# A change to a kernel

A Trainium2 kernel in raw Bass. Each change is traced through the code before it is run; then its result is given, and at the end why.

## The inputs

The reference program's inputs, by name, type and shape:

~~~text
x: float32 [32, 100, 512]
ctx_512: float32 [32, 361, 128]
L0_attn_wq: float32 [512, 16, 128]
L0_attn_wk: float32 [512, 16, 128]
L0_attn_wv: float32 [512, 16, 128]
L0_attn_wo: float32 [16, 128, 512]
L0_attn_q_scale: float32 [128]
L0_attn_k_scale: float32 [128]
L0_xattn_Wq: float32 [512, 512]
L0_xattn_Wkv_expand: float32 [1024, 128]
L0_xattn_Wout: float32 [512, 512]
L0_ffn_Wg: float32 [1408, 512]
L0_ffn_Wu: float32 [1408, 512]
L0_ffn_Wd: float32 [512, 1408]
L0_ffn_Wr: float32 [8, 512]
L0_ffn_Ag: float32 [8, 16, 512]
L0_ffn_Bg: float32 [8, 1408, 16]
L0_ffn_Au: float32 [8, 16, 512]
L0_ffn_Bu: float32 [8, 1408, 16]
L0_ffn_Ad: float32 [8, 16, 1408]
L0_ffn_Bd: float32 [8, 512, 16]
~~~

## The kernel

This version passes the check below. Parts that the changes do not touch are left out, as marked.

~~~python
from contextlib import ExitStack
import numpy as np
import concourse.bass as bass
from concourse import mybir
ALU = mybir.AluOpType
ACT = mybir.ActivationFunctionType
AX = mybir.AxisListType
F32 = mybir.dt.float32
F16 = mybir.dt.float16
BF16 = mybir.dt.bfloat16
P = 128
S = 100
E = 512
# ... lines 14 to 16 left out
HG = 4
NHG = H // HG
GB = 5
TILES = 25
# ... lines 21 to 23 left out
ROWS = 112
# ... lines 25 to 42 left out
def first_use(u):
    hg, t = divmod(u, TILES)
    return hg * 32 + max(0, -(-(t * P - (S - 1)) // S))
def projected_at(n):
    return [u for u in range(NHG * TILES) if first_use(u) - AHEAD == n]
def projected_step(u):
    return first_use(u) - AHEAD
def valued_at(n):
    return [u for u in range(NHG * TILES) if first_use(u) - 1 == n]
def summed_at(n):
    return [hg * TILES + t for hg in range(NHG) for t in range(TILES)
            if hg * 32 + (t * P + P - 1) // S + 2 == n]
# ... lines 55 to 58 left out
def decoder_layer(nc, x, wq, wk, wv, wo, q_scale, k_scale, ctxT_in, cwq, cwkv_in, cwo, wg, wu, wd,
                  ag, au, ad, bg, bu, bd, wr, x1, out):
    NB = x.shape[0] // S
# ... lines 62 to 64 left out
    STEPS, ALL = NHG * NB, NHG * TILES
    assert NB * S == TILES * P and NB == 32
    with ExitStack() as ctx:
# ... lines 68 to 71 left out
        mem = sb("mem", [P, MEM], F32)
# ... lines 73 to 99 left out
        xT_hi, xT_lo = cut([KC, TILES * P], F16), cut([KC, TILES * P], F16)
# ... lines 101 to 162 left out
        xr = cut([3, E])
# ... lines 164 to 168 left out
        pT = cut([2, 2 * HG, ROWS], F16)
# ... lines 170 to 196 left out
        names = ("ident0 ident half scales qks wld0 wld1 whi wlo xin0 xin1 xin2 bst mv var rstd xn lnT xhi "
                 "xlo qp kp sqq sqk ss ms rr qf khi klo qhi qlo qkT0 qkT1 vp ve vb0 vb1 s mx exp den rden "
                 "norm phi plo pz pT0 pT1 vlo o ohi olo w xr0 xr1 xr2 add st0 st1 st2")
        s = {n: sem("s_" + n) for n in names.split()}
        names = ("wld0 wld1 whi wlo wkv mask rank y yn_in ctx out bst mv var rstd yn lnT lnhi lnlo "
                 "qp qpe ck cke v ve sc mx sub exp den rden norm pT pTe pv ohi olo w x2 "
                 "rl top rexp chain spread mT mTe a am ahi alo base gb sg0 ub lora gs us sgs "
                 "h hhi hlo ad dt dsum dhi dlo yp add moved")
        c = {n: sem("c_" + n) for n in names.split()}
        block = ctx.enter_context(nc.Block())
        FIRST_STEP = projected_step(0) - 4
        def turned_tile(n):
            return [u for u in projected_at(n + 1) if u < TILES]
        def normed_tile(n):
            return [u for u in projected_at(n + 2) if u < TILES]
        def loaded_tile(n):
            return [u for u in projected_at(n + 4) if u < TILES]
        UNITS = []
        for n in range(FIRST_STEP, STEPS):
# ... lines 216 to 225 left out
        def load_step(piece):
            return ((FIRST_STEP, FIRST_STEP, -4, -2)[piece] if piece < 4
# ... lines 228 to 232 left out
        def turn_slots(u):
            return [u % SLOTS] + ([SLOTS] if u % SLOTS == 0 and u % TILES else [])
        def turned(u):
            return 16 * sum(len(turn_slots(k)) for k in range(u % 2, u + 1, 2))
        def value_runs(u):
            hg, t = divmod(u, TILES)
# ... lines 239 to 245 left out
        def stored(w):
            return 16 * (w // 3 + 1)
# ... lines 248 to 268 left out
        for nb in (GB, REST):
            n = (OUT_PIECES - sum(OUT_AFTER)) // (nb + 1) // 6
            OUT_AT[nb] = [[0, 0, 0, 0, 6 * n]] + [[n, n, n, n, 2 * n]] * (nb - 1) + [[n, n, n, 0, 3 * n]]
            assert sum(map(sum, OUT_AT[nb])) + sum(OUT_AFTER) == OUT_PIECES
        def out_tiles_at(b, nb, last_nb):
            done = [sum(map(sum, OUT_AT[nb][:n])) // (FC + 1) for n in (max(b - 1, 0), b)]
            return range(*done) if last_nb else range(0)
        QP_BANKS = (0, 1, 4, 5)
        def early_tiles(nb):
            nt, tm = tiles_of(nb)
            return [t for t in range(nt) if -(-(t + 1) * tm // S) <= nb - 1]
        w_src = [w.rearrange("(c p) n -> p c n", p=P) for w in (wq, wk, wv)]
        wo_src = wo.rearrange("(h d) n -> d h n", d=D)
        def piece_src(k):
            hg, m = divmod(k, 4)
            return (w_src[m][:, :, hg * 512:(hg + 1) * 512] if m < 3
                    else wo_src[:, hg * HG:(hg + 1) * HG, :])
        def piece(k, hi):
            hg, m = divmod(k, 4)
            qkv_hi, qkv_lo, out_hi, out_lo = w_a[hg % 2]
            if m < 3:
                return (qkv_hi if hi else qkv_lo)[:, :, m, :]
            return (out_hi if hi else out_lo)[:, :, :]
        B_PIECES = []
        def flat(ap):
            return ap if len(ap.shape) == 2 else ap.rearrange("p a b -> p (a b)")
        def add_piece(src, chunks, width, *parts):
            B_PIECES.append((src, chunks, width, parts))
        def add_pieces(hi, lo, src, chunks, width):
            step = max(1, 2048 // width)
            src = src.rearrange("(c p) n -> p c n", p=P)
            for a in range(0, chunks, step):
                b = min(chunks, a + step)
                add_piece(src[:, a:b, :], b - a, width,
                          (flat(hi)[:, a * width:b * width], flat(lo)[:, a * width:b * width],
                           0, (b - a) * width))
        for args in ((cwq_hi, cwq_lo, cwq, KC, E), (cwo_hi, cwo_lo, cwo, KC, E),
                     (wr_hi, wr_lo, wr, KC, NE), (ag_hi, ag_lo, ag, KC, P),
                     (au_hi, au_lo, au, KC, P), (ad_hi, ad_lo, ad, FC, P),
                     (bu_hi, bu_lo, bu, 1, F)):
            add_pieces(*args)
        for hi, lo, w in ((wg_hi, wg_lo, wg), (wu_hi, wu_lo, wu)):
            for e in range(KC):
                add_piece(w.rearrange("(c p) n -> p c n", p=P)[:, e:e + 1, :], 1, F,
                          (hi[e], lo[e], 0, F))
        add_piece(bg.rearrange("(c p) n -> p c n", p=P), 1, F,
                  (xT_hi[:, 0:3, 2 * F:], xT_lo[:, 0:3, 2 * F:], 0, 9 * P),
                  (xT_hi[:, 3, 2 * F:2 * F + 2 * P], xT_lo[:, 3, 2 * F:2 * F + 2 * P], 9 * P, F))
        add_pieces(bd_hi, bd_lo, bd, 1, E)
        add_pieces(wd_hi, wd_lo, wd, FC, E)
        assert len(B_PIECES) == 20
        B_FIRST = 6
        B_IN_A = len(B_SPLIT)
        def beside_first(b):
            return range(len(B_PIECES))[B_IN_A + 2 * b:B_IN_A + 2 * b + 2]
        LINKS = 18
        @block.sync
        def _(sp):
            def rows_of(dram, t0, nb):
                nt, tm = tiles_of(nb)
                return dram[bass.ds(t0, nt * tm), :].rearrange("(t p) e -> p t e", p=tm)
            def keys_of(b0, nb, skip=0):
                return ctxT_in[skip:, :, 0:S][bass.ds(b0, nb), :, :].rearrange("b l k -> l b k")
            def load_rows(buffer, src, nb, signal):
                nt, tm = tiles_of(nb)
                sp.dma_start(buffer[0:tm, 0:nt, :], src).then_inc(c[signal], 16)
            def load_keys(src, nb):
                sp.dma_start(ctxT[:, 0:nb * S].rearrange("l (b k) -> l b k", b=nb),
                             src).then_inc(c["ctx"], 16)
            def load_piece_b(n):
                src, chunks, width, _ = B_PIECES[n]
                if before_b(n) >= 0:
                    sp.wait_ge(c["wlo"], before_b(n) + 1)
                sp.dma_start(stage_b[:, slot_b(n), 0:chunks * width].rearrange(
                    "p (c n) -> p c n", c=chunks), src).then_inc(c[f"wld{slot_b(n)}"], 16)
            def load_piece(k):
                if k >= 2:
                    sp.wait_ge(s["wlo"], k - 1)
                sp.dma_start(stages[:, k % 2, :, :], piece_src(k)).then_inc(s[f"wld{k % 2}"], 16)
            def load_x(u):
# ... lines 349 to 366 stand in the diff
                    sp.wait_ge(s["s"], hg * NB + (t * P + P - 1) // S + 1)
                if u >= 2:
                    sp.wait_ge(s[f"qkT{u % 2}"], turned(u - 2))
                sp.wait_ge(s["klo"], u + 1)
                sp.wait_ge(s["qlo"], u + 1)
                for slot in turn_slots(u):
                    sp.dma_start_transpose(qkT[:, :, slot * P:(slot + 1) * P], split[:, u % 2, :]
                                           ).then_inc(s[f"qkT{u % 2}"], 16)
            def place_values(u):
                sp.wait_ge(s["vlo"], u + 1)
                if u >= 2:
                    sp.wait_ge(s[f"vb{u % 2}"], placed(u - 2))
                for n, row, to, count in value_runs(u):
                    if n >= 3:
                        sp.wait_ge(s["o"], n - 2)
                    sp.dma_start(v[to:to + count, n % 3, :, :], vt[row:row + count, u % 2, :, :]
                                 ).then_inc(s[f"vb{u % 2}"], 16)
            def turn_probs(n):
                sp.wait_ge(s["plo"], n + 1)
                if n >= 2:
                    sp.wait_ge(s["o"], n - 1)
                sp.dma_start_transpose(pT[:, n % 2, :, :],
                                       p_split[0:ROWS, n % 2, :, :, :].rearrange("p a h k -> p (a h k)")
                                       ).then_inc(s[f"pT{n % 2}"], 16)
# ... lines 391 to 403 stand in the diff
                    load_piece(k)
                if n == FIRST_STEP + 1:
                    for m, scale in enumerate((q_scale, k_scale)):
                        sp.dma_start(qf[:, m, :], scale.rearrange("d o -> o d").to_broadcast([P, D])
                                     ).then_inc(s["scales"], 16)
                for k in b_pieces_loaded(n):
                    if k == 0:
                        sp.wait_ge(s["w"], 3 * TILES)
                        sp.dma_start(cwkv[:, :], cwkv_in).then_inc(c["wkv"], 16)
                    load_piece_b(k)
                if n == B_ROWS:
                    sp.wait_ge(s["wlo"], 4 * NHG)
                    for w in range(3 * TILES, 3 * TILES + NT):
                        sp.wait_ge(s[f"st{w % 3}"], stored(w))
                    load_rows(yn, rows_of(x1, 0, GB), GB, "yn_in")
                    load_keys(keys_of(0, GB), GB)
                if 0 <= n + 1 < STEPS:
                    turn_probs(n + 1)
                for u in projected_at(n - 1):
                    turn_tile(u)
            def layer(g, nb, nxt):
                nt, tm = tiles_of(nb)
                t0 = sp.snap(g * GS) if nxt == GB else g * GS
                b0 = sp.snap(g * GB) if nxt == GB else g * GB
                if nxt:
                    ahead, keys = rows_of(x1[GS:, :], t0, nxt), keys_of(b0, nxt, GB)
                    sp.wait_ge(c["v"], g * GB + nb)
                    load_keys(keys, nxt)
                    sp.wait_ge(c["moved"], g + 1)
                    sp.wait_ge(c["yn"], g * 2 * NT + 2 * nt)
                    load_rows(yn, ahead, nxt, "yn_in")
                    sp.wait_ge(c["lnT"], (g + 1) * 2 * NT + tiles_of(nxt)[0])
                    load_rows(yn, ahead, nxt, "y")
# ... lines 437 to 442 stand in the diff
            load_rows(yn, rows_of(x1, 0, GB), GB, "y")
            for w in range(ALL - 3, ALL):
                sp.wait_ge(s[f"st{w % 3}"], stored(w))
            over_groups(sp, layer)
            sp.wait_ge(c["out"], 16 * (FULL + (REST > 0)))
        @block.gpsimd
        def _(pool):
            pool.memset(half[:, :], -0.5).then_inc(s["half"], 1)
            pool.memset(ident[:, :], 0.0).then_inc(s["ident0"], 1)
            pool.wait_ge(s["ident0"], 1)
            pool.affine_select(out=ident[:, :], in_=ident[:, :], compare_op=ALU.not_equal, fill=1.0,
                               base=0, pattern=[[-1, P]], channel_multiplier=1).then_inc(s["ident"], 1)
            pool.wait_ge(s["half"], 1)
            pool.memset(one[:, :], 1.0).then_inc(c["mask"], 1)
            pool.memset(ident16[:, :], 0.0).then_inc(c["mask"], 1)
            pool.memset(mask[:, :, :], 0.0).then_inc(c["mask"], 1)
            pool.wait_ge(c["mask"], 3)
            pool.affine_select(out=ident16[:, :], in_=ident16[:, :], compare_op=ALU.not_equal,
                               fill=1.0, base=0, pattern=[[-1, P]],
                               channel_multiplier=1).then_inc(c["mask"], 1)
            pool.affine_select(out=mask[0:S, :, :], in_=mask[0:S, :, :], compare_op=ALU.is_ge,
                               fill=-1e30, base=0, pattern=[[0, HG], [-1, S]],
                               channel_multiplier=1).then_inc(c["mask"], 1)
            def ln_power(u):
                pool.wait_ge(s["var"], u + 1)
                pool.tensor_tensor(rstd[:, u % 2:u % 2 + 1], var[:, :], half[:, 0:1],
                                   ALU.pow).then_inc(s["rstd"], 1)
            def rms_power(u):
                pool.wait_ge(s["ms"], u + 1)
                pool.tensor_tensor(rr[:, u % 2, :], ms[:, u % 2, :], half[:, 0:2 * HG],
                                   ALU.pow).then_inc(s["rr"], 1)
            def norm(n):
                pool.wait_ge(s["rden"], n + 1)
                pool.tensor_tensor(probs[0:S, :, :], probs[0:S, :, :],
                                   rden[0:S, :].unsqueeze(2).to_broadcast([S, HG, S]),
                                   ALU.mult).then_inc(s["norm"], 1)
            def probs_lo(n):
                pool.wait_ge(s["phi"], n + 1)
                pool.tensor_tensor(p_split[0:S, n % 2, 1, :, 0:S], probs[0:S, :, :],
                                   p_split[0:S, n % 2, 0, :, 0:S], ALU.subtract).then_inc(s["plo"], 1)
            def power(a, b, tm, count):
# ... lines 484 to 491 stand in the diff
                    ln_power(u)
# ... lines 493 to 498 stand in the diff
            for e in range(NE):
                pool.memset(rank[:, :, e:e + 1], float(NE - e)).then_inc(c["rank"], 1)
            def layer(g, nb, nxt):
                gs = nb * S
                for j in range(FC):
                    for i in range(3):
                        if i == 0:
                            pool.wait_ge(c["sg0"], g * FC + j + 1)
                            pool.wait_ge(c["ub"], g * FC + j + 1)
                        else:
                            pool.wait_ge(c["sgs"], g * 2 * FC + 2 * j + i)
                            pool.wait_ge(c["us"], g * 2 * FC + 2 * j + i)
                        if j:
                            pool.wait_ge(c["hlo"], g * 3 * FC + 3 * (j - 1) + i + 1)
                        pool.tensor_tensor(hh[:, i, 0:gs], gate[:, i, 0:gs],
                                           ub[:, 0:gs] if i == 0 else up[:, i - 1, 0:gs],
                                           ALU.mult).then_inc(c["h"], 1)
                    if nxt and j == LN_STATS_CHUNK:
                        nt, tm = tiles_of(nxt)
                        power(0, nt, tm, (g + 1) * (NT + 1) + 1)
                if nxt:
                    cross_attention(g + 1, nxt, nb)
            def cross_attention(g, nb, last_nb):
                nt, tm = tiles_of(nb)
                for b in range(nb):
                    for i in range(4):
                        pool.wait_ge(c["rden"], g * 4 * GB + 4 * b + i + 1)
                        pool.tensor_tensor(cprobs[0:S, i, :, :], cprobs[0:S, i, :, :],
                                           crden[0:S, i, :].unsqueeze(2).to_broadcast([S, HG, S]),
                                           ALU.mult).then_inc(c["norm"], 1)
                for t in range(nt):
                    power(t, t + 1, tm, g * (NT + 1) + t + 2)
                if last_nb:
                    pool.wait_ge(c["out"], g * 16)
                pool.wait_ge(c["x2"], g * NT + nt)
                pool.tensor_tensor(y[0:tm, 0:nt, :], yn[0:tm, 0:nt, :],
                                   one[0:tm, :].unsqueeze(2).to_broadcast([tm, nt, E]),
                                   ALU.mult).then_inc(c["moved"], 1)
            cross_attention(0, GB, 0)
            over_groups(pool, layer)
        @block.scalar
        def _(act):
            def split_hi(k):
                act.wait_ge(s[f"wld{k % 2}"], 16 * (k // 2 + 1))
                if k >= 8:
                    act.wait_ge(s["w"], TILES * (k // 4 - 1))
                act.activation(piece(k, True), stages[:, k % 2, :, :], ACT.Copy,
                               scale=W_SCALE).then_inc(s["whi"], 1)
            def split_b_hi(n):
                _, _, _, parts = B_PIECES[n]
                act.wait_ge(c[f"wld{slot_b(n)}"], 16 * fills_b(n))
                if n < 6:
                    act.wait_ge(s["w"], 3 * TILES)
                elif n == 6:
                    act.wait_ge(s["wlo"], 4 * NHG)
                elif n < 11:
                    act.wait_ge(s["vp"], 3 * TILES + F // P)
                    act.wait_ge(s["kp"], 3 * TILES + F // P)
                elif n < 15:
                    act.wait_ge(s["vp"], 3 * TILES + 2 * F // P)
                    act.wait_ge(s["kp"], 3 * TILES + 2 * F // P)
                elif n == 15:
                    act.wait_ge(s["vp"], ALL)
                    act.wait_ge(s["kp"], ALL)
                else:
                    act.wait_ge(s["w"], ALL)
                for hi, _, a, b in parts:
                    src = stage_b[:, slot_b(n), a:b]
                    if len(hi.shape) == 3:
                        src = src.rearrange("p (c n) -> p c n", c=hi.shape[1])
                    op = act.activation(hi, src, ACT.Copy, scale=W_SCALE)
                op.then_inc(c["whi"], 1)
            def rows_hi(u):
                act.wait_ge(s["lnT"], u + 1)
                act.activation(xT_hi[:, :, u * P:(u + 1) * P],
                               bank("rows", u).rearrange("p (c t) -> p c t", c=KC),
                               ACT.Copy).then_inc(s["xhi"], 1)
            def squares(u):
                for m, kind in enumerate(("q", "k")):
                    act.wait_ge(s[kind + "p"], u + 1)
                    if u or m:
                        act.wait_ge(s["ss"], 2 * u + m)
                    act.activation(sq[:, :, :], bank(kind, u).rearrange("p (h d) -> p h d", d=D),
                                   ACT.Square).then_inc(s["sq" + kind], 1)
            def split_qk(u):
                part = split[:, u % 2, :].rearrange("p (m a h d) -> p m a h d", m=2, a=2, h=HG)
                act.wait_ge(s["rr"], u + 1)
                if u >= 2:
                    act.wait_ge(s[f"qkT{u % 2}"], turned(u - 2))
                for h in range(HG):
                    act.activation(part[:, 1, 0, h, :], bank("k", u)[:, h * D:(h + 1) * D], ACT.Copy,
                                   scale=rr[:, u % 2, HG + h:HG + h + 1]).then_inc(s["khi"], 1)
                act.wait_ge(s["qf"], u + 1)
                act.activation(part[:, 0, 0, :, :], qf[:, :, :], ACT.Copy).then_inc(s["qhi"], 1)
            def exponentials(n):
                act.wait_ge(s["mx"], n + 1)
                if n:
                    act.wait_ge(s["plo"], n)
                for h in range(HG):
                    op = act.activation(probs[0:S, h, :], ps_s[0:S, h * S:(h + 1) * S], ACT.Exp,
                                        bias=mx[0:S, h:h + 1], accum_out=den[0:S, h:h + 1])
                op.then_inc(s["exp"], 1)
            def probs_hi(n):
                act.wait_ge(s["norm"], n + 1)
                if n == 0:
                    act.wait_ge(s["pz"], 1)
                if n >= 2:
                    act.wait_ge(s[f"pT{n % 2}"], 16 * (n // 2))
                act.activation(p_split[0:S, n % 2, 0, :, 0:S], probs[0:S, :, :],
                               ACT.Copy).then_inc(s["phi"], 1)
            def take_v(u):
                act.wait_ge(s["vp"], u + 1)
                if u >= 2:
                    act.wait_ge(s[f"vb{u % 2}"], placed(u - 2))
                act.activation(vt[:, u % 2, 0, :], ps_v[:, :], ACT.Copy,
                               scale=V_SCALE / (X_SCALE * W_SCALE)).then_inc(s["ve"], 1)
            def take_o_hi(n):
                act.wait_ge(s["o"], n + 1)
                old = n * S + S - 1 - ORING
                if old >= 0:
                    act.wait_ge(s["w"], old // P + 1)
# ... lines 620 to 624 left out
            for n in range(FIRST_STEP, STEPS + 2):
                if 0 <= n - 2 < STEPS:
                    take_o_hi(n - 2)
                if 0 <= n + 1 < STEPS:
# ... lines 629 to 635 left out
                if 0 <= n + 1 < STEPS:
# ... lines 637 to 648 left out
            def cross_attention(g, nb, last_nb):
# ... lines 650 to 666 left out
                for b in range(nb + 1):
                    for i in range(4):
                        if b:
                            r = 4 * (b - 1) + i
                            act.wait_ge(c["pT"], g * 4 * GB + r + 1)
# ... lines 672 to 741 left out
        def _(dve):
# ... lines 743 to 747 left out
            def split_b_lo(n):
                _, _, _, parts = B_PIECES[n]
                dve.wait_ge(c["whi"], n + 1)
                for hi, lo, a, b in parts:
                    src = stage_b[:, slot_b(n), a:b]
                    if len(hi.shape) == 3:
                        src = src.rearrange("p (c n) -> p c n", c=hi.shape[1])
                    op = dve.scalar_tensor_tensor(out=lo, in0=src, scalar=W_SCALE, in1=hi,
                                                  op0=ALU.mult, op1=ALU.subtract)
                op.then_inc(c["wlo"], 1)
            def ln_stats(u):
# ... lines 759 to 765 left out
                dve.tensor_scalar(var[:, :], mv[:, u % 2, 1:2], 1e-5, 1 / X_SCALE ** 2, ALU.add,
# ... lines 767 to 778 left out
            def sum_squares(u, m):
                i = u % 2
                dve.wait_ge(s["sq" + "qk"[m]], u + 1)
                dve.tensor_reduce(ss[:, i, m * HG:(m + 1) * HG], sq[:, :, :], AX.X,
                                  ALU.add).then_inc(s["ss"], 1)
            def mean_square(u):
                i = u % 2
                dve.wait_ge(s["ss"], 2 * u + 2)
                dve.tensor_scalar(ms[:, i, :], ss[:, i, :], 1.0 / D,
                                  1e-6 * (X_SCALE * W_SCALE) ** 2, ALU.mult,
                                  ALU.add).then_inc(s["ms"], 1)
# ... lines 790 to 835 left out
            def add_wo(w):
                dve.wait_ge(s["w"], w + 1)
                dve.wait_ge(s[f"xr{w % 3}"], 16 * (w // 3 + 1))
                dve.scalar_tensor_tensor(out=xr[:, w % 3, :], in0=ps_w[:, :],
                                         scalar=1.0 / (V_SCALE * W_SCALE), in1=xr[:, w % 3, :],
                                         op0=ALU.mult, op1=ALU.add).then_inc(s["add"], 1)
            def row_stats(count, a, b, tm):
# ... lines 843 to 850 left out
                dve.tensor_scalar(var[0:tm, a:b], mv[0:tm, a:b, 1], 1e-5, 1 / X_SCALE ** 2,
                                  ALU.add, ALU.mult).then_inc(c["var"], 1)
# ... lines 853 to 870 left out
            for n in range(FIRST_STEP, STEPS + 3):
                for w in summed_at(n - 1):
                    add_wo(w)
                if 0 <= n + 1 < STEPS:
                    largest_scores(n + 1)
                if 0 <= n - 2 < STEPS:
# ... lines 877 to 887 left out
                if 0 <= n + 1 < STEPS:
# ... lines 889 to 909 left out
            def add_out(g, t, tm):
# ... lines 911 to 913 left out
                dve.scalar_tensor_tensor(out=y[0:tm, t, :], in0=ps[0:tm, 7, :],
                                         scalar=1 / (H_SCALE * W_SCALE), in1=y[0:tm, t, :],
                                         op0=ALU.mult, op1=ALU.add).then_inc(c["add"], 1)
            def sum_down(g, gs):
# ... lines 918 to 923 left out
                dve.tensor_tensor(tmp[:, 0, 0:gs], tmp[:, 0, 0:gs], tmp[:, 1, 0:gs],
                                  ALU.add).then_inc(c["dsum"], 1)
# ... lines 926 to 928 left out
            def cross_attention(g, nb, last_nb):
# ... lines 930 to 946 left out
                def shift_scores(b, i):
# ... lines 948 to 951 left out
                    if b:
                        dve.wait_ge(c["pT"], n - 3)
# ... lines 954 to 957 left out
                def sum_probs(b, i):
                    n = g * 4 * GB + 4 * b + i
                    dve.wait_ge(c["exp"], n + 1)
                    dve.tensor_reduce(cden[0:S, i, :], cprobs[0:S, i, :, :], AX.X,
                                      ALU.add).then_inc(c["den"], 1)
                    dve.wait_ge(c["den"], n + 1)
                    dve.reciprocal(crden[0:S, i, :], cden[0:S, i, :]).then_inc(c["rden"], 1)
                def add_residual(t):
                    dve.wait_ge(c["w"], g * NT + t + 1)
                    dve.scalar_tensor_tensor(out=yn[0:tm, t, :], in0=ps[0:tm, t, :],
                                             scalar=1 / (CV_SCALE * W_SCALE), in1=yn[0:tm, t, :],
                                             op0=ALU.mult, op1=ALU.add).then_inc(c["x2"], 1)
# ... lines 970 to 1008 left out
            def layer(g, nb, nxt):
# ... lines 1010 to 1026 left out
                link(dve.tensor_reduce(col["d"][0:tm, 0:nt], p, AX.X, ALU.add))
                link(dve.reciprocal(col["r"][0:tm, 0:nt], col["d"][0:tm, 0:nt]))
                link(dve.tensor_tensor(p, p, wide("r"), ALU.mult))
                for k, w in enumerate(("w1", "w2")):
# ... lines 1031 to 1037 left out
                    if k == 0:
                        link(dve.scalar_tensor_tensor(out=p, in0=sel[0][0:tm, 0:nt, :], scalar=-2.0,
                                                      in1=p, op0=ALU.mult, op1=ALU.add))
# ... lines 1041 to 1061 left out
                for j in range(FC):
# ... lines 1063 to 1065 left out
                    for i in (1, 2):
# ... lines 1067 to 1070 left out
                        dve.tensor_tensor(gate[:, i, 0:gs], ps[:, 2 * i, 0:gs], gb[:, 0:gs],
                                          ALU.add).then_inc(c["gs"], 1)
                        dve.wait_ge(c["ub"], g * FC + j + 1)
                        dve.scalar_tensor_tensor(out=up[:, i - 1, 0:gs], in0=ps[:, 2 * i + 1, 0:gs],
                                                 scalar=H_SCALE / (X_SCALE * W_SCALE),
                                                 in1=ub[:, 0:gs], op0=ALU.mult,
                                                 op1=ALU.add).then_inc(c["us"], 1)
# ... lines 1078 to 1094 left out
        def _(pe):
# ... lines 1096 to 1114 left out
            def project_qk(u):
                hg, t = divmod(u, TILES)
# ... lines 1117 to 1125 left out
            def scores(n):
                hg, b = divmod(n, NB)
                u, first = hg * TILES + (b * S + S - 1) // P, hg * TILES + b * S // P
# ... lines 1129 to 1138 left out
            def project_v(u):
                hg, t = divmod(u, TILES)
# ... lines 1141 to 1149 left out
            def mix_values(n):
                pe.wait_ge(s[f"pT{n % 2}"], 16 * (n // 2 + 1))
                hg, b = divmod(n, NB)
                last = hg * TILES + (b * S + S - 1) // P
# ... lines 1154 to 1158 left out
                for h in range(HG):
                    a, b = h * D, (h + 1) * D
                    mm = three(ps_o[:, h * S:(h + 1) * S],
                               [(v[0:S, n % 3, 0, a:b], v[0:S, n % 3, 1, a:b],
                                 pT[0:S, n % 2, h, 0:S], pT[0:S, n % 2, HG + h, 0:S])])
                mm.then_inc(s["o"], 1)
            def project_wo(w):
                hg, t = divmod(w, TILES)
# ... lines 1167 to 1169 left out
                if w:
                    pe.wait_ge(s["add"], w)
# ... lines 1172 to 1174 left out
            for n in range(FIRST_STEP, STEPS + 2):
                if 0 <= n + 1 < STEPS:
# ... lines 1177 to 1183 left out
                if 0 <= n - 1 < STEPS:
                    mix_values(n - 1)
                for w in summed_at(n):
                    project_wo(w)
            pe.wait_ge(s["add"], ALL)
# ... lines 1189 to 1191 left out
            def turn_row(count, src, t, tm, bank):
                pe.wait_ge(c["yn"], count + t + 1)
                for e in range(KC):
                    mm = pe.transpose(ps[:, bank, e * tm:(e + 1) * tm],
                                      src[0:tm, t, e * P:(e + 1) * P], ident[0:tm, 0:tm])
# ... lines 1197 to 1202 left out
            def project_out(g, piece, tm):
# ... lines 1204 to 1207 left out
                elif j == 0:
                    pe.wait_ge(c["add"], g * NT + t)
# ... lines 1210 to 1227 left out
            def cross_attention(g, nb, last_nb):
# ... lines 1229 to 1287 left out
                for b in range(nb + 1):
# ... lines 1289 to 1304 left out
                    for i in range(4):
                        if b:
# ... lines 1307 to 1312 left out
                            mm.then_inc(c["pT"], 1)
# ... lines 1314 to 1337 left out
                if last_nb:
                    pe.wait_ge(c["add"], (g - 1) * NT + tiles_of(last_nb)[0])
# ... lines 1340 to 1381 left out
def kernel(x, ctx_512, L0_attn_wq, L0_attn_wk, L0_attn_wv, L0_attn_wo, L0_attn_q_scale,
# ... lines 1383 to 1416 left out
    args.append(nc.dram_tensor("x1", (B * S, E), F32, kind="Internal").ap())
# ... lines 1418 to 1421 left out
~~~

## The check

Each version is built for the chip and then run in the instruction-level simulator with its race detector on. The run must end, and the outputs must be finite and agree with the reference within bounds. A version can fail by a data race, a semaphore race, a deadlock, NaN or inf, wrong values, a read of memory that it has not written, or a refusal by the build. The simulator fills memory that was never written with NaN and refuses most reads of bytes that still belong to an earlier tile.

## Change 1, to the kernel above

~~~diff
--- before.py
+++ after.py
@@ -349,18 +349,6 @@
                 if u >= 3:
                     sp.wait_ge(s["lnT"], u - 2)
                 sp.dma_start(xin[:, u % 3, :], x[u * P:(u + 1) * P, :]).then_inc(s[f"xin{u % 3}"], 16)
-            def load_residual(w):
-                t = w % TILES
-                if w >= 3:
-                    sp.wait_ge(s[f"st{w % 3}"], stored(w - 3))
-                if w >= TILES:
-                    sp.wait_ge(s[f"st{(w - TILES) % 3}"], stored(w - TILES))
-                src = x if w < TILES else x1
-                sp.dma_start(xr[:, w % 3, :], src[t * P:(t + 1) * P, :]).then_inc(s[f"xr{w % 3}"], 16)
-            def store_sum(w):
-                t = w % TILES
-                sp.wait_ge(s["add"], w + 1)
-                sp.dma_start(x1[t * P:(t + 1) * P, :], xr[:, w % 3, :]).then_inc(s[f"st{w % 3}"], 16)
             def turn_tile(u):
                 if u >= SLOTS:
                     hg, t = divmod(u - SLOTS, TILES)
@@ -391,13 +379,6 @@
             for n in range(FIRST_STEP, STEPS + 3):
                 for u in valued_at(n - 1):
                     place_values(u)
-                for w in summed_at(n - 1):
-                    store_sum(w)
-                    if w + 2 < ALL:
-                        load_residual(w + 2)
-                if n == -3:
-                    load_residual(0)
-                    load_residual(1)
                 for u in loaded_tile(n):
                     load_x(u)
                 for k in pieces_loaded(n):
@@ -437,6 +418,8 @@
                 sp.wait_ge(c["add"], g * NT + nt)
                 b0 = sp.snap(g * GB) if nxt == GB else g * GB
                 sp.dma_start(rows_of(out, b0 * S, nb), y[0:tm, 0:nt, :]).then_inc(c["out"], 16)
+            for k in range(2):
+                sp.wait_ge(s[f"pT{k}"], 16 * (STEPS // 2))
             for n in range(B_IN_A, len(B_PIECES)):
                 load_piece_b(n)
             sp.wait_ge(c["lnT"], NT)
@@ -484,8 +467,20 @@
                 pool.wait_ge(c["var"], count)
                 pool.tensor_tensor(stats[3][0:tm, a:b], stats[2][0:tm, a:b], half[0:tm, a:b],
                                    ALU.pow).then_inc(c["rstd"], 1)
+            def load_residual(w):
+                t = w % TILES
+                if w >= 3:
+                    pool.wait_ge(s[f"st{w % 3}"], stored(w - 3))
+                if w >= TILES:
+                    pool.wait_ge(s[f"st{(w - TILES) % 3}"], stored(w - TILES))
+                src = x if w < TILES else x1
+                pool.dma_start(xr[:, w % 3, :], src[t * P:(t + 1) * P, :]).then_inc(s[f"xr{w % 3}"], 16)
+            def store_sum(w):
+                t = w % TILES
+                pool.wait_ge(s["add"], w + 1)
+                pool.dma_start(x1[t * P:(t + 1) * P, :], xr[:, w % 3, :]).then_inc(s[f"st{w % 3}"], 16)
             pool.memset(p_split[:, :, :, :, :], 0.0).then_inc(s["pz"], 1)
-            for n in range(FIRST_STEP, STEPS):
+            for n in range(FIRST_STEP, STEPS + 3):
                 for u in projected_at(n - 1):
                     rms_power(u)
                 for u in normed_tile(n):
@@ -493,6 +488,13 @@
                 if 0 <= n + 1 < STEPS:
                     norm(n + 1)
                     probs_lo(n + 1)
+                for w in summed_at(n - 1):
+                    store_sum(w)
+                    if w + 2 < ALL:
+                        load_residual(w + 2)
+                if n == -3:
+                    load_residual(0)
+                    load_residual(1)
                 if n == B_STATS:
                     power(0, NT, TM, 1)
             pool.wait_ge(s["wlo"], 4 * NHG)
~~~

### Trace

**Step 1. The diff, hunk by hunk.**
- Hunk 1 removes `load_residual` and `store_sum` from the sync program. They touch `xr[:, w % 3, :]`, DRAM `x`/`x1`, and semaphores `xr0..2`, `st0..2`, `add`.
- Hunk 2 removes their calls from the sync loop: `summed_at(n - 1)` and the start at `n == -3`.
- Hunk 3 adds sync waits on `pT0` and `pT1` at `16 * (STEPS // 2)`, before the tail `load_piece_b` calls.
- Hunk 4 defines both functions with `pool` as issuer, and lengthens the Pool loop from `STEPS` to `STEPS + 3`.
- Hunk 5 puts the calls after `norm`/`probs_lo` in each Pool step, and before `power` at `B_STATS`.

**Step 2. Trip counts.** The thresholds `3 * TILES` up to `ALL`, together with the four head groups they imply, give NHG = 4, STEPS = 128, ALL = 100. `summed_at` yields `hg*32 + (t*128+127)//100 + 2`. For w = 0 that is 3, for w = 1 it is 4, for w = 2 it is 5, for w = 3 it is 7. For w = 24 it is 33, for w = 25 it is 35. For w = 99 it is 96 + 31 + 2 = 129, so its store falls in Pool step 130. `range(FIRST_STEP, STEPS + 3)` ends at 130, so the last store is issued. No step holds two of them.

The lengthened trips do no extra work elsewhere: `norm` keeps its guard `0 <= n + 1 < STEPS`, and every `first_use` is below 128, so `projected_at` and `normed_tile` are empty there.

**Step 3. Are `xr` slots still ordered?** First trips: at n = -3 loads 0 and 1 fill slots 0 and 1. `FIRST_STEP` is `projected_step(0) - 4`, that is `-AHEAD - 4`, so a non-negative AHEAD reaches n = -3. At Pool step 4, store 0 waits `add` >= 1 and load 2 fills slot 2 with no wait. At step 5, store 1 is issued, then load 3 waits `st0` >= `stored(0)` = 16 before overwriting slot 0. A middle trip: store 50 waits `add` >= 51, then load 52 waits `st1` >= `stored(49)` = 272 and `st0` >= `stored(27)` = 160. The second wait guards the x1 read. At w = 98 and 99 the test `w + 2 < ALL` stops loading.

DVE waits `xr{w%3}` >= `16 * (w // 3 + 1)` before adding, and the store waits `add`. The Trainium skill's DMA page says that only the full 16 proves that data has landed and that a queue does not order dependent DMAs. Each dependency here has a full-count wait.

**Step 4. Can two DMAs feed one semaphore at once?** Load w + 3 waits the store of w, which waits `add`, which follows DVE's wait on load w. Store w + 3 needs load w + 3, hence store w complete. Each `xr` or `st` semaphore has one DMA in flight, and all of its increments moved together to Pool. No mixed increment can meet a wait.

**Step 5. Does Pool now block itself into a cycle?** Pool step n issues `norm(n + 1)` and `probs_lo(n + 1)`, then waits `add` for w in `summed_at(n - 1)`. DVE step n does `add_wo(w)` before `largest_scores(n + 1)`, and `norm(n + 1)` depends on the latter. So DVE must not need, for `add_wo(w)`, anything that Pool issues in step n. It needs load w, issued next to store w - 2, at least two Pool steps earlier, and `project_wo(w)`, from PE step n - 1. PE step n - 1 runs `mix_values(n - 2)`, whose probabilities left Pool in step n - 3 and were turned by sync in its step n - 3. For w = 2: DVE step 6, load issued in Pool step 4. For w = 99: step 130, load issued with store 97, step 128 at the latest. The dependencies run backwards in step number. The o splitting lines are left out, but are not altered.

**Step 6. Does the sync wait at `B_ROWS` hang?** It needs `st` for w = 75 upward by NT. With rows of GS = 500, the left-out tiling gives NT as probably 4, so w = 78: `summed_at` 96 + 5 + 2 = 103, Pool step 104. Sync formerly issued these stores itself, so `B_ROWS` cannot be earlier than that step. Before store 78 Pool has `norm(105)`, which needs scores 105, and `probs_lo(105)`, which needs the probabilities' split. `probs_hi(105)` waits the turn of 103, which sync issued in its step 102. Tile 7 of the last group has first use 104 and serves batch 9 (105 = 96 + 9); its turn precedes a `turn_probs` that would itself need those scores. Nothing found here depends on sync work behind the wait.

**Step 7. Waits lost by sync.** The removed ones are `add` and `st`, and later sync writes may have leaned on them.
- `load_x` has its `lnT` wait, `place_values` its `vb` and `o` waits, `turn_probs` its `plo` and `o` waits, and `load_piece` its `wlo` wait.
- `cwkv` and the first `stage_b` fill follow `sp.wait_ge(s["w"], 3 * TILES)`.
- `yn` and `ctxT` at `B_ROWS` follow the explicit `wlo` and `st` waits.
- Tail pieces: the names list has only `wld0` and `wld1` in `c`, so two stage slots; refills wait `c["wlo"]` on `before_b(n) + 1`. The last `add` wait formerly stood before them too.

Might a tail load overwrite phase-A bytes? `stage_b` and `yn` are already filled during the loop, so those bytes are not newly claimed. The layout itself is left out, so residual overlap cannot be excluded.

**Step 8. The new `pT` waits.** `turn_probs` runs n = 0..127, 64 per parity, each adding 16: 1024 = `16 * (128 // 2)`. Sync itself has issued every one before the waits, so they terminate.

**Step 9. x1 readers on sync.** The first group's rows come after `B_ROWS`' `st` waits. Later groups come after the loop over `range(ALL - 3, ALL)`: `stored(97)` = 528, `stored(98)` = 528, `stored(99)` = 544. These are cumulative, so all 100 stores have landed.

**Step 10. Is a Pool DMA legal here?** Both sides are F32, [128, 512], SBUF to or from DRAM, with no cast and no transpose. The Trainium skill's DMA page runs such copies as SWDGE, with rings in an SBUF carveout, and needs nothing for a transpose beside ordinary DMAs. Whether this kernel's allocation keeps that carveout is in left-out lines. VectorE blocking descriptor writing costs only time.

**Step 11. Pool after the loop.** `rank`, `cross_attention(0, ...)` and later work begin after store 99 is issued. PE, DVE and ACT loops need none of that to finish `add` 100, so the delay is harmless.

**Step 12. Weighing.** No printed line yields a failure. The riskiest new access is Pool's reload of an `xr` slot, closed by `pool.wait_ge(s[f"st{w % 3}"], stored(w - 3))`. The remaining doubts are hidden memory overlap behind the lost `add` wait (a data race) and the SWDGE carveout. The forecast is a pass.

Verdict before the run: it passes the check (chance of passing: 78 in 100).

### Result

The version failed with a data race.

~~~text
RaceCondition: Single-core race (core 0)
WRITE(mem) without proper synchronization with prior op READ(mem) which is PE instruction #7915, but this WRITE is only synchronized with PE instructions through #7900. The current op is SDMA packets on HWDGE queue of SP (qSPDynamicHW) engines 0,1,2,3,4,5,6,7,8,9,10,11,12,13,14,15 (#536 on engine 0).
Prior Instruction I-23867 :  PE Matmult out=[dt.float32@ps_set+3584:[[4096, 128], [1, 100]]] in=[dt.float16@mem_set+71376:[[106416, 100], [1, 100]], dt.float16@mem_set+96464:[[106416, 100], [1, 128]]] start_tensor_calc=False stop_tensor_calc=True tile_size=(128, 128) tile_position=(0, 0) 
Current Instruction I-1710 :  SP DMACopy out=[dt.float32@mem_set+35681:[[53208, 128], [1, 1408]]] in=[dt.float32@in_wu_set+540672:[[1408, 128], [1, 1408]]] queue=qSPDynamicHW mode=Copy oob_is_err=True cce_op=AluOpType.bypass single_packet=False ant_dge_precooked=True  update:S[c_wld0]+=16
~~~

## Trying a fix

The write is SP's `load_piece_b(14)`: offset 540672 = 384 * 1408 selects the fourth `wu` chunk. It covers float32 35681 to 37088. The PE read starts at float16 71376, float32 35688; its 100 by 100 operand with a 128-wide partner is `pT` against `v`. `turn_probs(127)` waits `o` >= 126, so SP knows `mix_values(125)`. Likely that ends at #7900, `project_wo(96)` takes twelve matmuls, and #7915 closes head 0 of `mix_values(126)`. The new `pT` waits cover transpose writes, not PE's reads. Removing `store_sum` from SP lost `add` >= 100, which follows `mix_values(127)`. Moving the final `st` waits ahead of the pieces restores it through store 99, and also covers the stores' `xr` reads, no longer in SP's rings; `o` alone would not.

~~~diff
--- before.py
+++ after.py
@@ -421,10 +421,10 @@
             for k in range(2):
                 sp.wait_ge(s[f"pT{k}"], 16 * (STEPS // 2))
+            for w in range(ALL - 3, ALL):
+                sp.wait_ge(s[f"st{w % 3}"], stored(w))
             for n in range(B_IN_A, len(B_PIECES)):
                 load_piece_b(n)
             sp.wait_ge(c["lnT"], NT)
             load_rows(yn, rows_of(x1, 0, GB), GB, "y")
-            for w in range(ALL - 3, ALL):
-                sp.wait_ge(s[f"st{w % 3}"], stored(w))
             over_groups(sp, layer)
             sp.wait_ge(c["out"], 16 * (FULL + (REST > 0)))
~~~

Store 99 is issued after `add` reaches 100, hence after `project_wo(99)` and every `mix_values`. Its completion on `st0` at 544 now precedes all tail pieces. No cycle arises: SP formerly waited for the same `add` before these pieces, and Pool issues store 99 in its loop without them. The counts are unchanged. A second overlap on another engine, or a later Pool fault, may still be hidden, but a pass is likely. Chance of passing: 86 in 100.

The patched version passed the check.

The run confirms that store completion ahead of the tail pieces closes the reported race; the patched version was not run on a chip. It cures the fault with more order than the message shows to be needed: the last three stores and the tail loads no longer overlap. Whether `xr` shares bytes with these pieces is in left-out lines. The change's `pT` waits stay, now redundant.

## Why change 1 failed

A buffer may be overwritten only by a write that is ordered after its last read. Here that is a write ordered after `mm.then_inc(s["o"], 1)` of the last `mix_values` on those bytes, directly or through a later signal such as `add`; the increment of the DMA that fills the buffer does not give that order. Before the change, sync's own `pe`-dependent wait in the last `store_sum` protected the tail loads. A chip could be harmed: the Trainium skill's architecture page says that engines run in parallel and synchronize only through semaphores.

The trace in hindsight. Step 8 is true but stops short. It asked only whether the new `pT` waits terminate ("so they terminate"), not what they prove. A wait on `pT` just before `load_piece_b` itself suggested that the loads reuse those bytes.

Step 7 saw the clue ("The last `add` wait formerly stood before them too") but never traced it to `project_wo` and `mix_values`. Its reason for closing, "`stage_b` and `yn` are already filled during the loop, so those bytes are not newly claimed", was an inference about a left-out layout, and it is the false step: the message shows piece 14 writing bytes from which PE still reads `pT`. A buffer filled in the loop need not have had each of its slots filled there. Step 12 then listed a data race behind the lost `add` wait only as a doubt, and wrongly named the reload of an `xr` slot as the riskiest access. The arithmetic of steps 2, 3 and 9 and the count in step 8 hold.

To carry over. When instructions move to another queue, trace each wait that left the old queue to the reads and writes that it ordered before the work remaining there; a substitute wait on the DMA that fills a buffer does not show that the buffer's reader has finished.
